# A change to a kernel

A Trainium2 kernel in raw Bass. Each change is traced through the code before it is run; then its result is given, and at the end why.

## The inputs

From the reference program:

~~~python
kernel_name = 'mk_seq_postln_d1_jaxref_r8_fe6ef7'
_drawn_inputs = setup_inputs
def setup_inputs(seed: int=0):
    np.random.seed(seed)
    _w = jnp.asarray
    def _L0_attn_setup():
        import jax, jax.numpy as jnp
        import numpy as np
        D = 128
        H = 16
        DH = D // H
        key = jax.random.key(seed)
        ks = jax.random.split(key, 7)
        s = 0.02
        return {'z': jax.random.normal(ks[0], (8, 128, D), dtype=jnp.float32), 'ln_w': jnp.ones((D,), dtype=jnp.float32), 'ln_b': jnp.zeros((D,), dtype=jnp.float32), 'W_qkv': jax.random.normal(ks[1], (D, 3 * D), dtype=jnp.float32) * s, 'b_qkv': jnp.zeros((3 * D,), dtype=jnp.float32), 'W_proj': jax.random.normal(ks[2], (D, D), dtype=jnp.float32) * s, 'b_proj': jnp.zeros((D,), dtype=jnp.float32)}
    _L0_attn_in = _L0_attn_setup()
    def _L0_ffn_setup():
        import jax, jax.numpy as jnp
        import numpy as np
        D = 128
        N_EXP = 8
        TOP_K = 1
        key = jax.random.key(seed)
        ks = jax.random.split(key, 7)
        s = 0.02
        return {'x': jax.random.normal(ks[0], (4, 256, D), jnp.float32), 'gate_w': jax.random.normal(ks[1], (D, N_EXP), jnp.float32) * s, 'gate_b': jnp.zeros((N_EXP,), jnp.float32), 'w1': jax.random.normal(ks[2], (N_EXP, D, 4 * D), jnp.float32) * s, 'b1': jnp.zeros((N_EXP, 4 * D), jnp.float32), 'w2': jax.random.normal(ks[3], (N_EXP, 4 * D, D), jnp.float32) * s, 'b2': jnp.zeros((N_EXP, D), jnp.float32)}
    _L0_ffn_in = _L0_ffn_setup()
    _d = {'L0_attn_z': _L0_attn_in['z'], 'L0_attn_ln_w': _L0_attn_in['ln_w'], 'L0_attn_ln_b': _L0_attn_in['ln_b'], 'L0_attn_W_qkv': _L0_attn_in['W_qkv'], 'L0_attn_b_qkv': _L0_attn_in['b_qkv'], 'L0_attn_W_proj': _L0_attn_in['W_proj'], 'L0_attn_b_proj': _L0_attn_in['b_proj'], 'L0_ffn_gate_w': _L0_ffn_in['gate_w'], 'L0_ffn_gate_b': _L0_ffn_in['gate_b'], 'L0_ffn_w1': _L0_ffn_in['w1'], 'L0_ffn_b1': _L0_ffn_in['b1'], 'L0_ffn_w2': _L0_ffn_in['w2'], 'L0_ffn_b2': _L0_ffn_in['b2']}
    _x0 = _d['L0_attn_z']
    _d['L0_attn_z'] = jax.random.normal(jax.random.fold_in(jax.random.key(seed), 1), (8, 512, 128), dtype=_x0.dtype)
    del _x0
    return _d
def setup_inputs(seed=0):
    import zlib
    import numpy as np
    out = dict(_drawn_inputs(seed))
    spreads = {'L0_attn_ln_w': (1.0, 0.6),
     'L0_attn_ln_b': (0.0, 0.8),
     'L0_attn_b_qkv': (0.0, 0.665),
     'L0_attn_b_proj': (0.0, 0.1),
     'L0_ffn_gate_b': (0.0, 0.5),
     'L0_ffn_b1': (0.0, 0.8),
     'L0_ffn_b2': (0.0, 0.474)}
    factors = {'L0_attn_W_qkv': 8.0,
     'L0_attn_W_proj': 4.265,
     'L0_ffn_gate_w': 3.063,
     'L0_ffn_w1': 5.991,
     'L0_ffn_w2': 5.461}
    for name, (base, spread) in spreads.items():
        noise = np.random.default_rng([zlib.crc32(name.encode()), seed]).standard_normal(out[name].shape)
        drawn = base * np.exp(spread * noise) if base else spread * noise
        out[name] = jnp.asarray(drawn.astype(out[name].dtype))
    for name, factor in factors.items():
        out[name] = (out[name] * factor).astype(out[name].dtype)
    return out
~~~

## The kernel

This version passes the check below. Parts that the changes do not touch are left out, as marked.

~~~python
import concourse.bass as bass
from concourse import mybir
from contextlib import ExitStack
F32 = mybir.dt.float32
BF16 = mybir.dt.bfloat16
I32 = mybir.dt.int32
U32 = mybir.dt.uint32
ALU = mybir.AluOpType
ACT = mybir.ActivationFunctionType
AX = mybir.AxisListType
P = 128
B, S, D = 8, 512, 128
H, DH = 16, 8
E, FF = 8, 512
QB = S // P
TILES = B * QB
GRP = 4
NG = H // GRP
UNITS = B * NG
PARTS = 3
ROWS = PARTS * PARTS * DH
KROWS = 96
HW = 32
EPS = 1e-5
SCALE = DH ** -0.5
ROW = D + 2
CAP = TILES * P + P
STEP = 8
NT = -(-(TILES + E - 1) // STEP) * STEP
GROUP = 4
# ... lines 31 to 37 left out
IN_RANGE = "the table is made of these values"
ROUND = 1.5 * 2.0 ** 23
def build(nc, z, ln_w, ln_b, w_qk, w_v, b_qk, b_v, w_proj, b_proj, gate_w, gate_b, w1, b1t, w2, b2, out):
    ctx = ExitStack()
    with ctx:
        def sb(name, shape, dt=F32):
            return ctx.enter_context(nc.sbuf_tensor(name, shape, dt))
# ... lines 45 to 48 left out
        routed = nc.dram_tensor("routed", (E * CAP, ROW), F32).ap()
        ident = sb("ident", [P, P])
        ident_b = sb("ident_b", [P, P], BF16)
        below = sb("below", [P, P], BF16)
        ones_b = sb("ones_b", [P, P], BF16)
        zero_rows = sb("zero_rows", [PARTS, S], BF16)
        one_rows = sb("one_rows", [PARTS, S], BF16)
        half = sb("half", [P, QB])
        ln_wc, ln_bc = sb("ln_wc", [P, 1]), sb("ln_bc", [P, 1])
        b_qkc = sb("b_qkc", [P, 2])
        wqk_sb = sb("wqk_sb", [P, 2 * D])
        wv_sb = sb("wv_sb", [P, D])
        bv_col = sb("bv_col", [P, 1])
        bv_rep = sb("bv_rep", [P, P])
        wp_sb = sb("wp_sb", [P, D])
        bp_sb = sb("bp_sb", [P, D])
        gw_sb = sb("gw_sb", [P, E])
        gb_sb = sb("gb_sb", [P, E])
        w1_sb = sb("w1_sb", [P, E * WCOLS])
        w2_sb = sb("w2_sb", [P, E * FC * D])
        x_sb = sb("x_sb", [P, TILES, D])
        v_all = sb("v_all", [P, TILES, D])
        mv = sb("mv", [P, TILES, 2])
        ve = sb("ve", [P, TILES])
        rstd = sb("rstd", [P, TILES])
        zstats = sb("zstats", [P, TILES, 6])
        zn = sb("zn", [P, 2, QB, D])
        znT = sb("znT", [P, 2, S])
        rest = sb("rest", [P, 2, 2, S])
        parts = sb("parts", [P, 2, 2, PARTS, S], BF16)
        qs = sb("qs", [KROWS, NG, GRP, S], BF16)
        ks = sb("ks", [KROWS, NG, GRP, S], BF16)
        vs = sb("vs", [P, NG, QB, GRP, HW])
# ... lines 82 to 86 left out
        oT = sb("oT", [P, NG, S])
# ... lines 88 to 99 left out
        onehot = sb("onehot", [P, QB, E], BF16)
        ranks = sb("ranks", [P, 2, QB, E])
        base = sb("base", [P, QB + 1, E])
# ... lines 103 to 109 stand in the diff
        pad_row = sb("pad_row", [P, ROW])
        count, tiles_of, ends0, ends1, weight_of = (sb(n, [1, E]) for n in
                                                    ("count", "tiles_of", "ends0", "ends1", "weight_of"))
        after, after_w = sb("after", [1, NT, E - 1]), sb("after_w", [1, NT, E - 1])
# ... lines 114 to 121 left out
        res = oT[:, 0:2].rearrange("p h (k d) -> p h k d", d=D)
        final = oT[:, 2:4].rearrange("p h (k d) -> p h k d", d=D)
        fstats = sb("fstats", [P, 2, GROUP, 6])
        fmean, fvar, frstd, fshift = (sb(n, [P, GROUP]) for n in ("fmean", "fvar", "frstd", "fshift"))
        res_number = sb("res_number", [P, GROUP], I32)
# ... lines 127 to 138 stand in the diff
            chosen_ok xT_ok xTc_ok mm1_ok gelu_ok mm2_ok yb_ok res_ok number_ok fstat_ok
            fmom_link frstd_ok final_ok""".split()
        sm = {n: sem(n) for n in names}
        pr = {n: [sem(f"{n}{k}") for k in range(2)] for n in
              "zn_ok zT_ok znT_ok q_ok k_ok v_ok hi_ok rest_ok mid_ok lo_ok v_all_ok".split()}
        z_in = [sem(f"z_in{b}") for b in range(B)]
        rows_in = [sem(f"rows_in{k}") for k in range(STEP)]
        loaded = [sem(f"unit_loaded{g}") for g in range(NG)]
        mrow_in = [sem(f"mrow_in{g}") for g in range(NG)]
        parts_out = [sem(f"parts_out{k}") for k in range(2)]
# ... lines 149 to 158 stand in the diff
            sq, dif, dd, both = (mom[:, k, :] for k in range(4))
            eng.tensor_tensor(sq, st[:, :, 2], st[:, :, 5], ALU.add).then_inc(sem_, 1)
            eng.tensor_tensor(dif, st[:, :, 1], st[:, :, 4], ALU.subtract).then_inc(sem_, 1)
            eng.tensor_tensor(both, st[:, :, 1], st[:, :, 4], ALU.add).then_inc(sem_, 1)
            eng.wait_ge(sem_, before + 3)
            eng.tensor_scalar(mean, both, 0.5, None, ALU.mult).then_inc(sem_, 1)
            eng.tensor_tensor(dd, dif, dif, ALU.mult).then_inc(sem_, 1)
            eng.wait_ge(sem_, before + 5)
            eng.tensor_scalar(dd, dd, 0.25, EPS, ALU.mult, ALU.add).then_inc(sem_, 1)
            eng.wait_ge(sem_, before + 6)
            eng.tensor_scalar(sq, sq, 1.0 / D, None, ALU.mult).then_inc(sem_, 1)
            eng.wait_ge(sem_, before + 7)
            eng.tensor_tensor(var, dd, sq, ALU.add).then_inc(sem_, 1)
        MOMENTS = 8
        @block.sync
        def _(sp):
# ... lines 175 to 200 stand in the diff
                                 .rearrange("o r j n -> (o r) j n")).then_inc(loaded[g], 16)
                    sp.dma_start(ks[r, g], k_parts[bass.ds(b, 1), s * DH:(s + PARTS) * DH,
                                                   GRP * g:GRP * (g + 1), :]
                                 .rearrange("o r j n -> (o r) j n")).then_inc(loaded[g], 16)
            def mrow_out(v, g):
                sp.wait_ge(sm["mrow_ok"], v + 1)
# ... lines 207 to 220 stand in the diff
            def slots(b, first, last, later, stored):
                for g in range(NG):
                    s = NG * b + g
# ... lines 224 to 235 stand in the diff
                        sp.wait_ge(sm["later_lo"], 2 * b)
                        store_parts(b + 1, 0)
            slots(0, True, False, True, False)
            w1e = w1_sb[:, :].rearrange("p (e c) -> p e c", e=E)
            sp.dma_start(w1e[:, :, 0:FF], w1.rearrange("e d f -> d e f"))\
              .then_inc(sm["moe_weights"], 16)
            sp.dma_start(w2_sb[:, :].rearrange("p (e c d) -> p (e c) d", e=E, d=D),
                         w2.rearrange("e (c f) d -> f (e c) d", f=P)).then_inc(sm["moe_weights"], 16)
            sp.dma_start(w1e[:, :, B1:B2], b1t).then_inc(sm["moe_weights"], 16)
            sp.dma_start(w1e[:, :, B2:WCOLS], b2.rearrange("(o e) d -> o e d", o=1).to_broadcast([P, E, D]))\
              .then_inc(sm["moe_weights"], 16)
            with sp.Fori(1, B - 2) as b:
                slots(b, False, False, True, True)
            slots(B - 2, False, False, False, True)
            slots(B - 1, False, True, False, False)
            def first_row(i):
                return nc.values_load(table[0:1, 0, bass.ds(i, 1)], engines=(mybir.EngineType.SP,), min_val=0,
# ... lines 253 to 260 stand in the diff
                for k in range(STEP):
                    at = first_row(STEP * (r + 1) + k)
                    sp.wait_ge(sm["fstat_ok"], STEP * r + k + 1)
                    load_rows(k, at)
            for h in range(2):
                sp.wait_ge(stored[h], 16 * NT // 2)
        @block.gpsimd
        def _(pool):
            pool.memset(ident[:, :], 0.0).then_inc(sm["ident_ok"], 1)
            pool.memset(ones_b[:, :], 1.0).then_inc(sm["ident_ok"], 1)
            pool.memset(half[:, :], -0.5)
            pool.wait_ge(sm["ident_ok"], 2)
            pool.affine_select(out=ident[:, :], in_=ident[:, :], compare_op=ALU.not_equal, fill=1.0, base=0,
# ... lines 274 to 281 stand in the diff
                pool.tensor_scalar(ve[:, r], mv[:, r, 1], EPS, None, ALU.add).then_inc(sm["ve_ok"], 1)
                pool.wait_ge(sm["ve_ok"], b + 1)
# ... lines 284 to 294 stand in the diff
                pool.iota(numbers[:, at:at + pat[0][1]], pattern=pat, base=start, channel_multiplier=ch)\
                    .then_inc(sm["consts2"], 1)
            pool.iota(token_i[:, :], pattern=[[P, QB]], base=0, channel_multiplier=1).then_inc(sm["consts2"], 1)
            pool.wait_ge(sm["consts2"], 6)
            pool.tensor_copy(numbers_f[:, :], numbers[:, :]).then_inc(sm["numbers_ok"], 1)
            pool.tensor_copy(token[:, :], token_i[:, :]).then_inc(sm["numbers_ok"], 1)
            pool.memset(pad_row[:, 0:D + 1], 0.0)
            pool.memset(pad_row[:, D + 1:ROW].bitcast(I32), FAR).then_inc(sm["numbers_ok"], 1)
            pool.wait_ge(sm["numbers_ok"], 3)
            pool.tensor_copy(base[:, QB, :], numbers_f[:, 0:E]).then_inc(sm["ranks_copied"], 1)
            pool.tensor_copy(y_sb[:, :, D + 1].bitcast(I32), token[:, :]).then_inc(sm["token_ok"], 1)
            def values(b, g):
# ... lines 307 to 313 stand in the diff
            pool.wait_ge(pr["v_all_ok"][1], 1)
            for b in range(2, B):
# ... lines 316 to 324 left out
            def twice(a):
                xb = x_sb[:, QB * (a + 2):QB * (a + 3), :]
                pool.wait_ge(sm["later_zn"], a + 1)
                pool.tensor_tensor(xb, xb, xb, ALU.add).then_inc(sm["later_twice"], 1)
                pool.wait_ge(sm["later_twice"], a + 1)
                pool.tensor_tensor(xb, xb, bp_sb[:, :].rearrange("p (o d) -> p o d", o=1)
                                   .to_broadcast([P, QB, D]), ALU.add).then_inc(sm["later_zb"], 1)
            def later_rests(a):
                for side in range(2):
                    pool.wait_ge(sm["later_hi"], 2 * a + side + 1)
# ... lines 335 to 348 left out
            def split_maxima(v):
# ... lines 350 to 356 left out
                pool.tensor_tensor(negm_r[:, :, :], m, hi, ALU.subtract).then_inc(sm["nm_link"], 1)
# ... lines 358 to 360 left out
                pool.tensor_tensor(lo, negm_r[:, :, :], mid, ALU.subtract).then_inc(sm["nm_ok"], 1)
            def norm_of(ob):
                pool.wait_ge(sm["ystat_ok"], QB * (ob + 1))
# ... lines 364 to 370 stand in the diff
                    pool.wait_ge(sm["place_link"], PL * ob + n)
                pool.wait_ge(sm["ranks_copied"], ob + 2)
                link(pool.tensor_copy(base[:, 0, :], base[:, QB, :]), 1)
                for t in range(QB):
                    link(pool.tensor_tensor(base[:, t + 1, :], base[:, t, :], ranks[:, 1, t, :], ALU.add), t + 2)
                link(pool.tensor_tensor(place[:, :, :], base[:, 0:QB, :], ranks[:, 0, :, :], ALU.add), QB + 2)
                link(pool.tensor_tensor(place[:, :, :], place[:, :, :], onehot[:, :, :], ALU.mult), QB + 3)
# ... lines 378 to 388 stand in the diff
                    .then_inc(sm["token_link"], 1)
                if nb < B - 1:
                    pool.wait_ge(sm["routed_out"], 16 * QB * nb)
                pool.wait_ge(sm["token_link"], nb)
                pool.tensor_copy(rows_of(nb)[:, :, D + 1].bitcast(I32), token[:, :]).then_inc(sm["token_ok"], 1)
            def slots(b, first, last, later):
                for g in range(NG):
                    if not (last and g == NG - 1):
                        split_maxima(NG * b + g + 1)
                    if not (first and g == 0) and not (last and g > 0):
# ... lines 399 to 405 stand in the diff
                    if g == 2:
                        if not first:
# ... lines 408 to 413 left out
                        later_lows(b)
            split_maxima(0)
# ... lines 416 to 431 stand in the diff
                moments(pool, fstats[:, h], fmean[:, :], fvar[:, :], sm["fmom_link"], (MOMENTS + 2) * n)
                pool.wait_ge(sm["fmom_link"], (MOMENTS + 2) * n + MOMENTS)
                pool.tensor_tensor(frstd[:, :], fvar[:, :], half[:, :], ALU.pow).then_inc(sm["fmom_link"], 1)
                pool.wait_ge(sm["fmom_link"], (MOMENTS + 2) * n + MOMENTS + 1)
# ... lines 436 to 443 stand in the diff
                        .then_inc(stored[h], 16)
            for n in range(NT // GROUP):
                store(n)
        @block.vector
        def _(dve):
            V = nc.vector
            def z_stats(b):
                dve.wait_ge(z_in[b], 16)
                for t in range(QB):
                    V.bn_stats(zstats[:, QB * b + t, :], x_sb[:, QB * b + t, :]).then_inc(sm["stat_link"], 1)
                dve.wait_ge(sm["stat_link"], QB * b + QB)
# ... lines 455 to 488 stand in the diff
            for b in range(2):
                xb = x_sb[:, QB * b:QB * (b + 1), :]
# ... lines 491 to 497 stand in the diff
                    dve.wait_ge(sm["nm_ok"], v - 1)
                dve.wait_ge(sm["max_ok"], n + 1)
# ... lines 500 to 502 left out
            def row_sums(ob, qb):
# ... lines 504 to 506 left out
                V.reciprocal(rec[:, :], by_head[:, :, DH]).then_inc(sm["rec_ok"], 1)
            def normalise(ob, qb):
                o = by_head
                dve.wait_ge(sm["rec_ok"], QB * ob + qb + 1)
                V.tensor_tensor(o_sb[:, qb, :].rearrange("p (h d) -> p h d", d=DH), o[:, :, 0:DH],
                                rec[:, :].rearrange("p (h o) -> p h o", o=1).to_broadcast([P, H, DH]),
                                ALU.mult).then_inc(sm["norm_ok"], 1)
# ... lines 514 to 554 left out
                V.tensor_reduce(total[:, :], ex[:, :, :], AX.X, ALU.add).then_inc(sm["total_ok"], 1)
# ... lines 556 to 560 left out
            def slots(b, first, last, later):
                for g in range(NG):
                    s = NG * b + g
                    more = not (last and g >= 2)
                    for kc in range(QB):
# ... lines 566 to 585 left out
                        if not first and (g, kc) in PROJECT_AT:
                            if PROJECT_AT[g, kc] == 0:
                                dve.wait_ge(sm["token_ok"], b)
                                dve.wait_ge(sm["later_zb"], b if not last else b - 1)
                            residual(b - 1, PROJECT_AT[g, kc], y_sb)
                    if not first and g == 3:
                        weight(b - 1, y_sb)
            for v in range(2):
# ... lines 594 to 602 stand in the diff
            slots(B - 2, False, False, False)
            slots(B - 1, False, True, False)
            ob = B - 1
# ... lines 606 to 615 left out
            def link(op):
                links[0] += 1
                op.then_inc(sm["route_link"], 1)
# ... lines 619 to 625 stand in the diff
            link(V.tensor_scalar(ends1[:, :], ends0[:, :], ROUND, None, ALU.add))
            link(V.tensor_scalar(tiles_of[:, :], ends1[:, :], -ROUND, None, ALU.add))
# ... lines 628 to 648 left out
            dve.wait_ge(sm["moe_weights"], 64)
            def choose(i, k):
                e = nc.values_load(table[0:1, 1, bass.ds(i, 1)], engines=(mybir.EngineType.DVE,), min_val=0,
                                   max_val=E - 1, skip_runtime_bounds_check_because=IN_RANGE)
                if not (isinstance(i, int) and i < GROUP):
                    dve.wait_ge(sm["gelu_ok"], i - GROUP + 1)
                    dve.wait_ge(sm["yb_ok"], i - GROUP + 1)
                V.tensor_copy(chosen[:, k % GROUP, :], w1_sb[:, bass.ds(e * WCOLS, WCOLS)])\
                 .then_inc(sm["chosen_ok"], 1)
            def add_bias(i, k, r):
                dve.wait_ge(rows_in[k], 16 * (r + 1))
                dve.wait_ge(sm["mm2_ok"], i + 1)
                V.tensor_tensor(yb[:, k % 2, :], ps[:, 4 + k % 2, 0:D], chosen[:, k % GROUP, B2:WCOLS], ALU.add)\
                 .then_inc(sm["yb_ok"], 1)
            def combine(i, k, r):
                h, c = k // GROUP, k % GROUP
                dve.wait_ge(sm["yb_ok"], i + 1)
                V.scalar_tensor_tensor(out=res[:, h, c, :], in0=yb[:, k % 2, :], scalar=rows[:, k, D:D + 1],
                                       in1=rows[:, k, 0:D], op0=ALU.mult, op1=ALU.add).then_inc(sm["res_ok"], 1)
                V.tensor_copy(res_number[:, c:c + 1], rows[:, k, D + 1:ROW].bitcast(I32)).then_inc(sm["number_ok"], 1)
                if c == GROUP - 1:
                    if not (isinstance(r, int) and r == 0):
                        dve.wait_ge(stored[h], 16 * GROUP * r)
# ... lines 672 to 674 left out
                V.bn_stats(fstats[:, h, c, :], res[:, h, c, :]).then_inc(sm["fstat_ok"], 1)
# ... lines 676 to 690 left out
            steps(NT // STEP - 1, False, True)
            add_bias(NT - 1, STEP - 1, NT // STEP - 1)
            combine(NT - 1, STEP - 1, NT // STEP - 1)
# ... lines 694 to 717 stand in the diff
                if not (isinstance(s, int) and s == 0 and kc < 2):
                    act.wait_ge(sm["pv_ok"], QB * s + kc - 1)
                k = GRP * (kc % 2) + 2 * jp
                A.activation(probs[:, k:k + 2, :], ps[:, 2 * jp:2 * jp + 2, :], ACT.Exp, scale=SCALE)\
                 .then_inc(sm["exp_ok"], 1)
            def copy_pv(s, g, b=None):
# ... lines 724 to 726 left out
                A.activation(oT[:, g, :], ps[:, 6, :], ACT.Copy).then_inc(sm["pv_copied"], 1)
            def copy_mrow(v):
                act.wait_ge(sm["mT_ok"], v + 1)
                A.activation(mrow[:, :], ps[0:PARTS * GRP, MISC, :], ACT.Copy).then_inc(sm["mrow_ok"], 1)
            def copy_oT(ob, qb):
                act.wait_ge(sm["oT_ok"], QB * ob + qb + 1)
                A.activation(oT_sb[:, :], ps[:, MISC, 0:P], ACT.Copy).then_inc(sm["oT_copied"], 1)
            def copy_x1T(ob):
                act.wait_ge(sm["x1T_ok"], ob + 1)
                A.activation(x1T[:, :], ps[:, MISC, :], ACT.Copy).then_inc(sm["x1T_copied"], 1)
# ... lines 737 to 739 left out
            def later_znT(a):
                act.wait_ge(sm["later_zT"], a + 1)
                A.activation(znT[:, 0, :], ps[:, MISC, :], ACT.Identity, bias=ln_bc[:, 0:1],
                             scale=ln_wc[:, 0:1]).then_inc(sm["later_znT"], 1)
# ... lines 744 to 797 left out
            slots(B - 2, False, False, False)
            slots(B - 1, False, True, False)
            copy_pv(UNITS - 1, NG - 1)
            for qb in range(QB):
# ... lines 802 to 807 stand in the diff
                    act.wait_ge(sm["mm1_ok"], i - 1)
                A.activation(xT[:, k % 2, :], ps[:, 0, 0:P], ACT.Copy).then_inc(sm["xTc_ok"], 1)
            def gelu(i, k):
# ... lines 811 to 813 left out
                for c in range(FC):
                    last = A.activation(hidT[:, k % 2, P * c:P * (c + 1)], ps[:, 1 + k % 2, P * c:P * (c + 1)],
                                        ACT.Gelu, bias=chosen[:, k % GROUP, B1 + c:B1 + c + 1])
                last.then_inc(sm["gelu_ok"], 1)
# ... lines 818 to 826 stand in the diff
                    if not (last and k >= STEP - 2):
# ... lines 828 to 834 stand in the diff
            copy_xT(1, 1)
            gelu(0, 0)
            steps(0, True, False)
            with act.Fori(1, NT // STEP - 1) as r:
# ... lines 839 to 842 left out
        def _(pe):
            T = nc.tensor
            pe.wait_ge(sm["ident_ok"], 5)
            for par in range(2):
                pe.wait_ge(pr["zn_ok"][par], 1)
# ... lines 848 to 859 stand in the diff
                                    wv_sb[:, :], start=True, stop=True)
                last.then_inc(pr["v_ok"][par], 1)
            pe.wait_ge(sm["bv_ok"], 1)
            T.matmul(ps[:, 0, 0:D], bv_rep[:, :], wp_sb[:, :], start=True, stop=True).then_inc(sm["bias_ok"], 1)
            for par in range(2):
# ... lines 865 to 873 stand in the diff
                    pe.wait_ge(sm["max_used"], n - 1)
                T.matmul(ps[:, 4 + qb % 2, :], qs[:, g, j, P * qb:P * (qb + 1)], ks[:, g, j, :],
# ... lines 876 to 894 left out
            def maxima_to_rows(v):
                pe.wait_ge(sm["nm_ok"], v + 1)
                for qb in range(QB):
                    last = T.matmul(ps[0:PARTS * GRP, MISC, P * qb:P * (qb + 1)],
                                    negm_p[:, qb].rearrange("p a j -> p (a j)"), ident_b[:, :],
                                    start=True, stop=True)
                last.then_inc(sm["mT_ok"], 1)
# ... lines 902 to 1016 left out
            def slots(b, first, last, later):
                for g in range(NG):
# ... lines 1019 to 1021 left out
                    if more:
                        pe.wait_ge(loaded[(g + 2) % NG], LOAD * (b + (g + 2) // NG + 1))
# ... lines 1024 to 1026 left out
                    for kc in range(QB):
# ... lines 1028 to 1037 left out
                        elif not (first and g == 0):
                            pv(s - 1, (g - 1) % NG, QB - 1)
                        ahead(kc, 3)
# ... lines 1041 to 1050 stand in the diff
            slots(B - 2, False, False, False)
            slots(B - 1, False, True, False)
            ob = B - 1
            pv(UNITS - 1, NG - 1, QB - 1)
            pe.wait_ge(sm["ranks_copied"], ob + 1)
# ... lines 1056 to 1060 left out
            pe.wait_ge(sm["y_ok"], TILES)
# ... lines 1062 to 1065 left out
            pe.wait_ge(sm["moe_weights"], 64)
            def expert_of(i):
                return nc.values_load(table[0:1, 1, bass.ds(i, 1)], engines=(mybir.EngineType.PE,), min_val=0,
                                      max_val=E - 1, skip_runtime_bounds_check_because=IN_RANGE)
# ... lines 1070 to 1136 left out
~~~

## The check

Each version is built for the chip and then run in the instruction-level simulator with its race detector on. The run must end, and the outputs must be finite and agree with the reference within bounds. A version can fail by a data race, a semaphore race, a deadlock, NaN or inf, wrong values, a read of memory that it has not written, or a refusal by the build. The simulator fills memory that was never written with NaN and refuses most reads of bytes that still belong to an earlier tile.

## Change 1, to the kernel above

~~~diff
--- before.py
+++ after.py
@@ -103,7 +103,7 @@
         place = sb("place", [P, QB, E])
         slot = sb("slot", [P, 2, QB], U32)
         token = sb("token", [P, QB])
-        pad_slot = sb("pad_slot", [P, E], U32)
+        pad_at = sb("pad_at", [1, E], I32)
         numbers = sb("numbers", [P, 2 * E + 1 + 2 * NT], I32)
         numbers_f = sb("numbers_f", [P, 2 * E + 1 + 2 * NT])
         token_i = sb("token_i", [P, QB], I32)
@@ -127,12 +127,12 @@
         out_number = sb("out_number", [P, 2, GROUP], I32)
         ps = ctx.enter_context(nc.psum_tensor("ps", [P, 8, 512], F32))
         MISC = 7
-        names = """consts consts2 weights moe_weights ident_ok stat_link stat_ok ve_ok rstd_ok ones_in bv_ok
+        names = """consts consts2 cleared qk_weights weights moe_weights ident_ok stat_link stat_ok ve_ok rstd_ok ones_in bv_ok
             bias_ok bias_added
             max_ok max_used nm_link nm_ok mT_ok mrow_ok pair_ok exp_ok vs_ok pv_ok pv_copied
             tr_ok rec_ok norm_ok oT_ok oT_copied proj_ok y_ok ystat_ok mom_link yrstd_ok x1_ok
             x1T_ok x1T_copied logits_ok lg_ok top_ok shifted_ok is_top_ok cand_ok found_ok onehot_ok ex_ok
-            total_ok weight_ok ranks_ok ranks_copied place_link token_link token_ok slot_ok pads_ok
+            total_ok weight_ok ranks_ok ranks_copied place_link token_link token_ok pads_ok pads_out
             link numbers_ok route_link table_ok routed_out
             later_zn later_twice later_zb later_zT later_znT later_q later_k later_qk_copied later_hi later_rest
             later_mid later_lo later_v
@@ -149,10 +149,16 @@
         stored = [sem(f"stored{h}") for h in range(2)]
         LOAD = 16 * 7
         STORE = 16 * 3
-        NP = 10
         block = ctx.enter_context(nc.Block())
         def rows_of(ob):
             return y_last if isinstance(ob, int) and ob == B - 1 else y_sb
+        def store_pads(eng, engine, experts):
+            eng.wait_ge(sm["pads_ok"], 1)
+            eng.wait_ge(sm["numbers_ok"], 3)
+            for e in experts:
+                at = nc.values_load(pad_at[0:1, e:e + 1], engines=(engine,), min_val=0, max_val=E * CAP - P,
+                                    skip_runtime_bounds_check_because=IN_RANGE)
+                eng.dma_start(routed[bass.ds(at, P), :], pad_row[:, :]).then_inc(sm["pads_out"], 16)
         def heads(rows_):
             return rows_[:, :].rearrange("p (o n) -> p o n", o=1).to_broadcast([PARTS, GRP, S])
         def moments(eng, st, mean, var, sem_, before):
@@ -175,26 +181,30 @@
             zt = z.rearrange("(t p) d -> p t d", p=P)
             col = lambda a: a.rearrange("(p o) -> p o", o=1)
             row = lambda a: a.rearrange("(o n) -> o n", o=1).to_broadcast([P, a.shape[0]])
-            for b in range(B):
+            def load_z(b):
                 sp.dma_start(x_sb[:, QB * b:QB * (b + 1), :], zt[:, QB * b:QB * (b + 1), :]).then_inc(z_in[b], 16)
-                if b == 1:
-                    with nc.allow_non_contiguous_dma(reason="a few columns of parameters"):
-                        for dst, src in ((ln_wc[:, :], col(ln_w)), (ln_bc[:, :], col(ln_b)),
-                                         (b_qkc[:, :], b_qk.rearrange("(s p) -> p s", p=P)),
-                                         (wqk_sb[:, :], w_qk), (wv_sb[:, :], w_v), (bv_col[:, :], col(b_v)),
-                                         (wp_sb[:, :], w_proj), (bp_sb[:, :], row(b_proj)),
-                                         (gw_sb[:, :], gate_w), (gb_sb[:, :], row(gate_b))):
-                            sp.dma_start(dst, src).then_inc(sm["weights"], 16)
+            load_z(0)
+            with nc.allow_non_contiguous_dma(reason="a few columns of parameters"):
+                for dst, src in ((ln_wc[:, :], col(ln_w)), (ln_bc[:, :], col(ln_b)),
+                                 (b_qkc[:, :], b_qk.rearrange("(s p) -> p s", p=P)), (wqk_sb[:, :], w_qk)):
+                    sp.dma_start(dst, src).then_inc(sm["qk_weights"], 16)
+                load_z(1)
+                for dst, src in ((wv_sb[:, :], w_v), (bv_col[:, :], col(b_v)), (wp_sb[:, :], w_proj),
+                                 (bp_sb[:, :], row(b_proj)), (gw_sb[:, :], gate_w), (gb_sb[:, :], row(gate_b))):
+                    sp.dma_start(dst, src).then_inc(sm["weights"], 16)
+            for b in range(2, B):
+                load_z(b)
             def store_parts(b, par):
                 sp.dma_start(q_parts[bass.ds(b, 1)].rearrange("o (t d) h n -> (o d h) t n", t=PARTS),
                              parts[:, par, 0]).then_inc(parts_out[par], 16)
                 kd = k_parts[bass.ds(b, 1)].rearrange("o (t d) h n -> (o d h) t n", t=5)
                 sp.dma_start(kd[:, 0:PARTS, :], parts[:, par, 1]).then_inc(parts_out[par], 16)
                 sp.dma_start(kd[:, PARTS:5, :], parts[:, par, 1, 0:2]).then_inc(parts_out[par], 16)
-            def load(b, g, parts_stored=None):
+            def zeros(g):
                 sp.dma_start(qs[ROWS:ROWS + PARTS, g, :, :], heads(zero_rows)).then_inc(loaded[g], 16)
-                if parts_stored is not None:
-                    parts_stored()
+            def ones(g):
+                sp.dma_start(ks[ROWS:ROWS + PARTS, g, :, :], heads(one_rows)).then_inc(sm["ones_in"], 16)
+            def load(b, g):
                 for s in range(PARTS):
                     r = slice(s * PARTS * DH, (s + 1) * PARTS * DH)
                     sp.dma_start(qs[r, g], q_parts[bass.ds(b, 1), :, GRP * g:GRP * (g + 1), :]
@@ -207,14 +217,19 @@
                 for a in range(PARTS):
                     sp.dma_start(qs[ROWS + a:ROWS + a + 1, g, :, :], mrow[GRP * a:GRP * (a + 1), :])\
                       .then_inc(mrow_in[g], 16)
-            sp.wait_ge(sm["consts"], 5)
-            for g in range(NG):
-                sp.dma_start(ks[ROWS:ROWS + PARTS, g, :, :], heads(one_rows)).then_inc(sm["ones_in"], 16)
+            sp.wait_ge(sm["consts"], 4)
+            ones(0)
+            zeros(0)
             sp.wait_ge(pr["lo_ok"][0], 2)
             store_parts(0, 0)
             sp.wait_ge(parts_out[0], STORE)
-            for g in range(3):
-                load(0, g)
+            load(0, 0)
+            sp.wait_ge(sm["cleared"], 2)
+            for g in range(1, NG):
+                ones(g)
+                if g < 3:
+                    zeros(g)
+                    load(0, g)
             sp.wait_ge(pr["lo_ok"][1], 2)
             store_parts(1, 1)
             mrow_out(0, 0)
@@ -224,12 +239,13 @@
                     if not (last and g > 0):
                         if not (first and g == 0):
                             sp.wait_ge(sm["pair_ok"], 2 * QB * s)
-                        if g == 1 and first:
-                            load(b + 1, 0, lambda: sp.wait_ge(parts_out[1], STORE))
-                        elif g == 1:
-                            load(b + 1, 0, lambda: sp.wait_ge(parts_out[0], STORE * (b + 1)))
-                        else:
-                            load(b + (g + 3) // NG, (g + 3) % NG)
+                        zeros((g + 3) % NG)
+                        if g == 1:
+                            if first:
+                                sp.wait_ge(parts_out[1], STORE)
+                            else:
+                                sp.wait_ge(parts_out[0], STORE * (b + 1))
+                        load(b + (g + 3) // NG, (g + 3) % NG)
                     if not (last and g == NG - 1):
                         mrow_out(s + 1, (g + 1) % NG)
                     if g == 0 and stored:
@@ -253,8 +269,10 @@
                                       max_val=E * CAP - P, skip_runtime_bounds_check_because=IN_RANGE)
             def load_rows(k, at):
                 sp.dma_start(rows[:, k, :], routed[bass.ds(at, P), :]).then_inc(rows_in[k], 16)
+            store_pads(sp, mybir.EngineType.SP, range(E // 2))
             sp.wait_ge(sm["table_ok"], 1)
-            sp.wait_ge(sm["routed_out"], 16 * (TILES + E))
+            sp.wait_ge(sm["routed_out"], 16 * TILES)
+            sp.wait_ge(sm["pads_out"], 16 * E)
             for k in range(STEP):
                 load_rows(k, first_row(k))
             with sp.Fori(0, NT // STEP - 1) as r:
@@ -274,8 +292,6 @@
                                pattern=[[-1, P]], channel_multiplier=1).then_inc(sm["ident_ok"], 1)
             pool.affine_select(out=below[:, :], in_=ones_b[:, :], compare_op=ALU.is_gt, fill=0.0, base=0,
                                pattern=[[1, P]], channel_multiplier=-1).then_inc(sm["ident_ok"], 1)
-            pool.wait_ge(sm["ident_ok"], 4)
-            pool.tensor_copy(ident_b[:, :], ident[:, :]).then_inc(sm["ident_ok"], 1)
             def rstd_of(b):
                 r = slice(QB * b, QB * (b + 1))
                 pool.wait_ge(sm["stat_ok"], b + 1)
@@ -284,11 +300,18 @@
                 pool.tensor_tensor(rstd[:, r], ve[:, r], half[:, :], ALU.pow).then_inc(sm["rstd_ok"], 1)
             rstd_of(0)
             rstd_of(1)
+            pool.wait_ge(sm["rstd_ok"], 2)
+            for t in (qs, ks):
+                pool.memset(t[64:KROWS, 1:NG, :, :].rearrange("p g j n -> p (g j n)").bitcast(U32), 0)\
+                    .then_inc(sm["cleared"], 1)
+            pool.wait_ge(sm["cleared"], 2)
+            pool.memset(vs[:, :, :, :, :], 0.0).then_inc(sm["cleared"], 1)
+            pool.wait_ge(sm["cleared"], 3)
+            pool.memset(vs[:, :, :, :, DH:DH + 1], 1.0).then_inc(sm["cleared"], 1)
             for side in range(2):
-                for par in range(2):
-                    pool.wait_ge(pr["mid_ok"][par], side + 1)
-                    pool.tensor_tensor(parts[:, par, side, 2], rest[:, par, side], parts[:, par, side, 1],
-                                       ALU.subtract).then_inc(pr["lo_ok"][par], 1)
+                pool.wait_ge(pr["mid_ok"][1], side + 1)
+                pool.tensor_tensor(parts[:, 1, side, 2], rest[:, 1, side], parts[:, 1, side, 1],
+                                   ALU.subtract).then_inc(pr["lo_ok"][1], 1)
             pool.memset(token[:, :], 0.0)
             for at, pat, start, ch in ((0, [[CAP, E]], 0, 0), (E, [[-1, E]], E, 0), (2 * E, [[0, 1]], 0, 1),
                                        (2 * E + 1, [[P, NT]], 0, 0), (2 * E + 1 + NT, [[1, NT]], 0, 0)):
@@ -307,7 +330,7 @@
                 src = v_all[:, QB * b:QB * (b + 1), GRP * DH * g:GRP * DH * (g + 1)]
                 pool.tensor_copy(vs[:, g, :, :, 0:DH], src.rearrange("p c (j d) -> p c j d", d=DH))\
                     .then_inc(sm["vs_ok"], 1)
-            pool.wait_ge(sm["consts"], 5)
+            pool.wait_ge(sm["cleared"], 4)
             pool.wait_ge(pr["v_all_ok"][0], 1)
             for g in range(NG):
                 values(0, g)
@@ -364,7 +387,7 @@
                 moments(pool, ystats, ymean[:, :], yvar[:, :], sm["mom_link"], MOMENTS * ob)
                 pool.wait_ge(sm["mom_link"], MOMENTS * (ob + 1))
                 pool.tensor_tensor(yrstd[:, :], yvar[:, :], half[:, :], ALU.pow).then_inc(sm["yrstd_ok"], 1)
-            def route(ob):
+            def slots_of(ob):
                 PL = QB + 7
                 def link(op, n):
                     op.then_inc(sm["place_link"], 1)
@@ -378,11 +401,13 @@
                 for n, w in ((4, 4), (5, 2), (6, 1)):
                     link(pool.tensor_tensor(place[:, :, 0:w], place[:, :, 0:w], place[:, :, w:2 * w], ALU.add),
                          QB + n)
-                link(pool.tensor_copy(slot[:, ob % 2, :], place[:, :, 0]), QB + 7)
+                link(pool.tensor_copy(slot[:, ob % 2, :], place[:, :, 0]), PL)
+            def scatter(ob):
                 pool.wait_ge(sm["weight_ok"], ob + 1)
                 pool.wait_ge(sm["x1_ok"], ob + 1)
                 for t in range(QB):
-                    pool.indirect_dma_start(routed[:, :], bass.IndirectOffsetOnAxis(ap=slot[:, ob % 2, t:t + 1], axis=0),
+                    pool.indirect_dma_start(routed[:, :],
+                                            bass.IndirectOffsetOnAxis(ap=slot[:, ob % 2, t:t + 1], axis=0),
                                             rows_of(ob)[:, t, :], None).then_inc(sm["routed_out"], 16)
             def next_numbers(nb):
                 pool.tensor_scalar(token[:, :], token[:, :], float(S), None, ALU.add)\
@@ -399,7 +424,8 @@
                         pool.wait_ge(sm["pv_ok"], QB * (NG * b + g))
                         values(b if g == 0 else b + 1, (g - 1) % NG)
                     if g == 0 and b > 1:
-                        route(b - 2)
+                        slots_of(b - 2)
+                        scatter(b - 2)
                         next_numbers(b - 1)
                     if g == 1 and later:
                         later_zn(b)
@@ -416,16 +442,12 @@
             for b in range(B):
                 slots(b, b == 0, b == B - 1, b < B - 2)
             next_numbers(B - 1)
-            route(B - 2)
+            slots_of(B - 2)
             norm_of(B - 1)
             x1_of(B - 1)
-            route(B - 1)
-            pool.tensor_scalar(pad_slot[:, :], base[:, QB, :], numbers_f[:, 2 * E:2 * E + 1], None, ALU.add)\
-                .then_inc(sm["pads_ok"], 1)
-            pool.wait_ge(sm["pads_ok"], 1)
-            for e in range(E):
-                pool.indirect_dma_start(routed[:, :], bass.IndirectOffsetOnAxis(ap=pad_slot[:, e:e + 1], axis=0),
-                                        pad_row[:, :], None).then_inc(sm["routed_out"], 16)
+            scatter(B - 2)
+            slots_of(B - 1)
+            scatter(B - 1)
             def store(n):
                 h = n % 2
                 pool.wait_ge(sm["fstat_ok"], GROUP * (n + 1))
@@ -436,8 +458,8 @@
                 pool.tensor_tensor(fshift[:, :], fmean[:, :], frstd[:, :], ALU.mult).then_inc(sm["fmom_link"], 1)
                 pool.wait_ge(sm["fmom_link"], (MOMENTS + 2) * (n + 1))
                 pool.tensor_scalar(fshift[:, :], fshift[:, :], -1.0, None, ALU.mult).then_inc(sm["frstd_ok"], 1)
-                pool.wait_ge(sm["final_ok"], n + 1)
                 for k in range(GROUP):
+                    pool.wait_ge(sm["final_ok"], GROUP * n + k + 1)
                     pool.indirect_dma_start(
                         out[:, :], bass.IndirectOffsetOnAxis(ap=out_number[:, h, k:k + 1].bitcast(U32), axis=0),
                         final[:, h, k, :], None, bounds_check=TILES * P - 1, oob_is_err=False)\
@@ -455,34 +477,36 @@
                 for t in range(QB):
                     last = V.bn_aggr(mv[:, QB * b + t, :], zstats[:, QB * b + t, :])
                 last.then_inc(sm["stat_ok"], 1)
-            def zn_of(b, k):
-                for t in range(QB):
-                    last = V.tensor_scalar(zn[:, k, t, :], x_sb[:, bass.ds(QB * b + t, 1), :]
-                                           .rearrange("p o d -> p (o d)"), mv[:, bass.ds(QB * b + t, 1), 0],
-                                           rstd[:, bass.ds(QB * b + t, 1)], ALU.subtract, ALU.mult)
+            def zn_of(b):
+                for t in range(QB):
+                    n = QB * b + t
+                    last = V.tensor_scalar(zn[:, b, t, :], x_sb[:, n, :], mv[:, n, 0:1], rstd[:, n:n + 1],
+                                           ALU.subtract, ALU.mult)
                 return last
+            V.memset(zero_rows[:, :], 0.0).then_inc(sm["consts"], 1)
+            V.memset(one_rows[:, :], 1.0).then_inc(sm["consts"], 1)
+            for t in (qs, ks):
+                V.memset(t[64:KROWS, 0, :, :].rearrange("p j n -> p (j n)").bitcast(U32), 0)\
+                 .then_inc(sm["consts"], 1)
             z_stats(0)
             z_stats(1)
-            V.memset(zero_rows[:, :], 0.0).then_inc(sm["consts"], 1)
-            V.memset(one_rows[:, :], 1.0).then_inc(sm["consts"], 1)
             for b in range(2):
                 dve.wait_ge(sm["rstd_ok"], b + 1)
-                zn_of(b, b).then_inc(pr["zn_ok"][b], 1)
-            for t in (qs, ks):
-                V.memset(t[64:KROWS, :, :, :].rearrange("p g j n -> p (g j n)").bitcast(U32), 0)\
-                 .then_inc(sm["consts"], 1)
-            dve.wait_ge(sm["weights"], 16 * NP)
+                zn_of(b).then_inc(pr["zn_ok"][b], 1)
+            dve.wait_ge(sm["weights"], 16 * 6)
             V.tensor_copy(bv_rep[:, :], bv_col[:, :].to_broadcast([P, P])).then_inc(sm["bv_ok"], 1)
-            for side, name in ((0, "q_ok"), (1, "k_ok")):
-                for par in range(2):
+            for par in range(2):
+                for side, name in ((0, "q_ok"), (1, "k_ok")):
                     dve.wait_ge(pr[name][par], 1)
                     dve.wait_ge(pr["hi_ok"][par], side + 1)
                     V.scalar_tensor_tensor(
                         out=rest[:, par, side], in0=ps[:, 2 + 2 * side + par, :], scalar=b_qkc[:, side:side + 1],
                         in1=parts[:, par, side, 0], op0=ALU.add, op1=ALU.subtract).then_inc(pr["rest_ok"][par], 1)
-            V.memset(vs[:, :, :, :, :], 0.0).then_inc(sm["link"], 1)
-            dve.wait_ge(sm["link"], 1)
-            V.memset(vs[:, :, :, :, DH:DH + 1], 1.0).then_inc(sm["consts"], 1)
+                if par == 0:
+                    for side in range(2):
+                        dve.wait_ge(pr["mid_ok"][par], side + 1)
+                        V.tensor_tensor(parts[:, par, side, 2], rest[:, par, side], parts[:, par, side, 1],
+                                        ALU.subtract).then_inc(pr["lo_ok"][par], 1)
             dve.wait_ge(sm["bias_ok"], 1)
             V.tensor_tensor(bp_sb[:, :], ps[:, 0, 0:D], bp_sb[:, :], ALU.add).then_inc(sm["bias_added"], 1)
             dve.wait_ge(sm["bias_added"], 1)
@@ -491,7 +515,8 @@
                 V.scalar_tensor_tensor(out=xb, in0=xb, scalar=2.0, in1=bp_sb[:, :]
                                        .rearrange("p (o d) -> p o d", o=1).to_broadcast([P, QB, D]),
                                        op0=ALU.mult, op1=ALU.add)
-            z_stats(2)
+            for b in range(2, B):
+                z_stats(b)
             def maximum(v, par, j, qb):
                 n = GRP * QB * v + QB * j + qb
                 if j == 0 and qb == 0 and not (isinstance(v, int) and v < 2):
@@ -594,9 +619,6 @@
                 for j in range(GRP):
                     for qb in range(QB):
                         maximum(v, v, j, qb)
-                    if (v, j) == (1, 0):
-                        for b in range(3, B):
-                            z_stats(b)
             slots(0, True, False, True)
             with dve.Fori(1, B - 2) as b:
                 slots(b, False, False, True)
@@ -619,7 +641,8 @@
                 dve.wait_ge(sm["route_link"], links[0])
             first_row = numbers_f[0:1, 2 * E + 1:2 * E + 1 + NT]
             tile_no = numbers_f[0:1, 2 * E + 1 + NT:]
-            dve.wait_ge(sm["pads_ok"], 1)
+            dve.wait_ge(sm["place_link"], (QB + 7) * (B - 1) + QB + 1)
+            V.tensor_copy(pad_at[:, :], base[0:1, QB, :]).then_inc(sm["pads_ok"], 1)
             link(V.tensor_tensor(count[:, :], base[0:1, QB, :], numbers_f[0:1, 0:E], ALU.subtract))
             c0 = count[:, :]
             link(V.tensor_scalar(ends0[:, :], c0, 1.0 / P, (P - 1) / (2.0 * P), ALU.mult, ALU.add))
@@ -694,24 +717,36 @@
         @block.scalar
         def _(act):
             A = nc.scalar
-            act.wait_ge(sm["weights"], 16 * NP)
-            for par in range(2):
+            act.wait_ge(sm["ident_ok"], 4)
+            A.activation(ident_b[:, :], ident[:, :], ACT.Copy).then_inc(sm["ident_ok"], 1)
+            act.wait_ge(sm["qk_weights"], 16 * 4)
+            def first_znT(par):
                 act.wait_ge(pr["zT_ok"][par], 1)
                 A.activation(znT[:, par, :], ps[:, par, :], ACT.Identity, bias=ln_bc[:, 0:1],
                              scale=ln_wc[:, 0:1]).then_inc(pr["znT_ok"][par], 1)
-            for side, name in ((0, "q_ok"), (1, "k_ok")):
-                for par in range(2):
-                    act.wait_ge(pr[name][par], 1)
-                    A.activation(parts[:, par, side, 0], ps[:, 2 + 2 * side + par, :], ACT.Identity,
-                                 bias=b_qkc[:, side:side + 1]).then_inc(pr["hi_ok"][par], 1)
-                for par in range(2):
-                    act.wait_ge(pr["rest_ok"][par], side + 1)
-                    A.activation(parts[:, par, side, 1], rest[:, par, side], ACT.Copy)\
-                     .then_inc(pr["mid_ok"][par], 1)
-            for par in range(2):
+            def first_hi(par, side):
+                act.wait_ge(pr[("q_ok", "k_ok")[side]][par], 1)
+                A.activation(parts[:, par, side, 0], ps[:, 2 + 2 * side + par, :], ACT.Identity,
+                             bias=b_qkc[:, side:side + 1]).then_inc(pr["hi_ok"][par], 1)
+            def first_mid(par, side):
+                act.wait_ge(pr["rest_ok"][par], side + 1)
+                A.activation(parts[:, par, side, 1], rest[:, par, side], ACT.Copy).then_inc(pr["mid_ok"][par], 1)
+            def first_values(par):
                 act.wait_ge(pr["v_ok"][par], 1)
                 A.activation(v_all[:, QB * par:QB * (par + 1), :].rearrange("p c d -> p (c d)"),
                              ps[:, 6 + par, :], ACT.Copy).then_inc(pr["v_all_ok"][par], 1)
+            first_znT(0)
+            first_znT(1)
+            first_hi(0, 0)
+            first_hi(0, 1)
+            first_mid(0, 0)
+            first_mid(0, 1)
+            first_hi(1, 0)
+            first_hi(1, 1)
+            first_mid(1, 0)
+            first_mid(1, 1)
+            first_values(0)
+            first_values(1)
             def exps(s, kc, jp):
                 n = 2 * QB * s + 2 * kc + jp
                 act.wait_ge(sm["pair_ok"], n + 1)
@@ -802,6 +837,7 @@
                 copy_oT(B - 1, qb)
             copy_x1T(B - 1)
             gate_exp(B - 1)
+            store_pads(act, mybir.EngineType.Activation, range(E // 2, E))
             def copy_xT(i, k):
                 act.wait_ge(sm["xT_ok"], i + 1)
                 if not (isinstance(i, int) and i < 2):
@@ -818,9 +854,8 @@
             def finish(n, h):
                 act.wait_ge(sm["frstd_ok"], n + 1)
                 for k in range(GROUP):
-                    last = A.activation(final[:, h, k, :], res[:, h, k, :], ACT.Identity,
-                                        scale=frstd[:, k:k + 1], bias=fshift[:, k:k + 1])
-                last.then_inc(sm["final_ok"], 1)
+                    A.activation(final[:, h, k, :], res[:, h, k, :], ACT.Identity, scale=frstd[:, k:k + 1],
+                                 bias=fshift[:, k:k + 1]).then_inc(sm["final_ok"], 1)
             def steps(r, first, last):
                 for k in range(STEP):
                     i = STEP * r + k
@@ -828,7 +863,7 @@
                         copy_xT(i + 2, (k + 2) % STEP)
                     if not (last and k == STEP - 1):
                         gelu(i + 1, (k + 1) % STEP)
-                    if k % GROUP == GROUP - 2 and not (first and k < GROUP):
+                    if k % GROUP == GROUP - 1 and not (first and k < GROUP):
                         n = (STEP // GROUP) * r + k // GROUP - 1
                         finish(n, (k // GROUP - 1) % 2)
             copy_xT(0, 0)
@@ -848,12 +883,13 @@
                 for t in range(QB):
                     last = T.transpose(ps[:, par, P * t:P * (t + 1)], zn[:, par, t, :], ident[:, :])
                 last.then_inc(pr["zT_ok"][par], 1)
-            pe.wait_ge(sm["weights"], 16 * NP)
-            for side, name in ((0, "q_ok"), (1, "k_ok")):
-                for par in range(2):
-                    pe.wait_ge(pr["znT_ok"][par], 1)
+            pe.wait_ge(sm["qk_weights"], 16 * 4)
+            for par in range(2):
+                pe.wait_ge(pr["znT_ok"][par], 1)
+                for side, name in ((0, "q_ok"), (1, "k_ok")):
                     T.matmul(ps[:, 2 + 2 * side + par, :], wqk_sb[:, D * side:D * (side + 1)],
                              znT[:, par, :], start=True, stop=True).then_inc(pr[name][par], 1)
+            pe.wait_ge(sm["weights"], 16 * 6)
             for par in range(2):
                 for t in range(QB):
                     last = T.matmul(ps[:, 6 + par, P * t:P * (t + 1)], znT[:, par, P * t:P * (t + 1)],
@@ -865,9 +901,7 @@
                 pe.wait_ge(pr["rest_ok"][par], 2)
                 pe.wait_ge(pr["hi_ok"][par], 2)
                 pe.wait_ge(pr["v_all_ok"][par], 1)
-            pe.wait_ge(sm["bias_added"], 1)
-            pe.wait_ge(sm["consts"], 5)
-            pe.wait_ge(sm["ones_in"], 16 * NG)
+            pe.wait_ge(sm["consts"], 4)
             def maximum_scores(v, g, j, qb):
                 n = GRP * QB * v + QB * j + qb
                 if not (isinstance(n, int) and n < 2):
@@ -1041,10 +1075,15 @@
                         after_pv(b, g, kc, first, last, later)
             for v in range(2):
                 pe.wait_ge(loaded[v], LOAD)
+                if v == 1:
+                    pe.wait_ge(sm["cleared"], 2)
                 for j in range(GRP):
                     for qb in range(QB):
                         maximum_scores(v, v, j, qb)
-            maxima_to_rows(0)
+                    if (v, j) == (1, 0):
+                        pe.wait_ge(sm["bias_added"], 1)
+                        maxima_to_rows(0)
+            pe.wait_ge(sm["ones_in"], 16 * NG)
             slots(0, True, False, True)
             with pe.Fori(1, B - 2) as b:
                 slots(b, False, False, True)
~~~

### Trace

1. Hunks in order.
 - `pad_slot` [P,E] U32 becomes `pad_at` [1,E] I32.
 - Semaphores: `cleared`, `qk_weights` and `pads_out` come, `slot_ok` goes.
 - `store_pads` is new: register-addressed DMAs on SP and ACT.
 - SP: weights split 4 + 6 around `load_z(1)`; `zeros` leaves `load`; group 0 loads first.
 - SP end: waits 16*TILES on `routed_out` and 16*E on `pads_out`.
 - Pool: the `ident_b` copy leaves; memsets of qs/ks groups 1..3 and of vs arrive; only par 1 lows stay.
 - Pool: `route` splits into `slots_of`/`scatter`; `final_ok` is waited per tile.
 - DVE: group 0 memsets, par 0 lows, all `z_stats` early, `pad_at`.
 - ACT: `ident_b`, reordered prologue, `final_ok` per tile, `finish` moved from k%4==2 to k%4==3.
 - PE: par-outer q/k; waits on `bias_added` and `ones_in` moved later.

2. Pads. `slots_of(ob)` makes 1+4+1+1+3+1 = 11 links, so `PL` = 11 holds. DVE waits 11*7+5 = 82: base copy plus four adds of block 7, so `base[:, QB]` is final and nothing rewrites it. `pad_at` is a converting copy, then `pads_ok`. `pad_row` is covered by `numbers_ok` 3, since its first memset precedes the incrementing one on Pool. Row ranges: tokens end at base-1, pads take base..base+127, and CAP has P spare rows, so scatters and pads write disjoint rows. SP waits 128 on `pads_out`, the sum of all eight DMAs. Nothing bad here.

3. Does ACT's `store_pads` close a cycle? It follows `gate_exp(B-1)`, which `weight_ok` needs. `pads_ok` needs Pool's `slots_of(7)`, after `scatter(6)`, which wants `weight_ok` 7 and `x1_ok` 7. None of that lies behind ACT's wait in printed code. `slot` half 0 is rewritten by `slots_of(6)` after `next_numbers(6)` waited 16*4*6, so block 4's reads are done.

4. Weights. `b_qkc` is now counted in `qk_weights`, while DVE waits only `weights` 96. DVE's read in the rest step follows `hi_ok`, incremented by ACT after `qk_weights` 64, so it is ordered. PE waits 64 before wqk_sb and 96 before wv_sb and wp_sb.

5. Prologue banks. q0=2, k0=4, q1=3, k1=5, v=6,7, znT=0,1. ACT reads bank 2 in `first_hi(0,0)`, DVE after `hi_ok`; ACT then reads bank 4. `rest_ok` and `mid_ok` reach 1 then 2 per parity in side order. Bank 0's bias product follows `znT_ok[0]`. `bias_added` is waited before `maxima_to_rows(0)`; the scores before that use banks 4 and 5 only, so bank 0 is safe until slots.

6. Clears. DVE gives `consts` 4, Pool gives `cleared` 4. SP waits `consts` 4 before group 0 and `cleared` 2 before groups 1..3; PE waits `cleared` 2 for v=1; `values` waits `cleared` 4. `ident_ok` gets 4 from Pool and 1 from ACT, and PE waits 5. Each zeroed range has a writer before its first reader.

7. `ones_in`. Question: what orders `ones(0)` before PE's first read of ks rows 72..74? The write is `sp.dma_start(ks[ROWS:ROWS + PARTS, g, :, :], heads(one_rows)).then_inc(sm["ones_in"], 16)`. The read is `T.matmul(..., qs[:, g, j, ...], ks[:, g, j, :]`, with all 96 partitions. PE waits `loaded[v]` 112 = zeros + 6 part loads, which does not count `ones`. `pe.wait_ge(sm["ones_in"], 16 * NG)` now stands after all 32 maximum scores. No printed SP wait covers `ones_in`. The Trainium skill's DMA page says DMAs issued on one queue or engine are not ordered and that the author's ordering is the completion semaphore. `ones` and `zeros` have like shapes, so they may share SDMA engines, and the strongly ordered increment of `zeros` could follow the data of `ones` on the chip; that is a side effect of shape, not a wait on this DMA. Values survive, as qs rows 72..74 are zero and ks holds 0 or 1. As accesses, the write and the read have no semaphore between them, for g=0 and again for g=1.

8. Early `maxima_to_rows(0)` at (1,0). It needs `nm_ok` 1, hence 16 maxima by DVE; DVE runs these freely, having finished its z_stats, so Pool's rstd loop also ends. `mrow_out(0,0)` then overwrites qs rows 72..74 of group 0 only after all v=0 scores. No cycle.

9. `finish`. Question: is res still protected from the next round? ACT at step k issues `copy_xT(i+2)`, `gelu(i+1)`, then `finish`. Before, finish for n=2r-1 ran at k=2, after gelu(8r+3) and before gelu(8r+4). Now it runs at k=3, after gelu(8r+4). It reads `res[:, 1, 0..3]`.

10. DVE's next write of those bytes is combine(8r+4): k=4, h=1, c=0, `out=res[:, h, c, :]`. Its printed waits are `yb_ok` i+1 and, through `add_bias`, `mm2_ok` i+1 and `rows_in`. mm2(8r+4) needs gelu(8r+4), which used to imply that finish(2r-1) had completed ahead of it on ACT's FIFO queue. Now gelu(8r+4) stands in front of finish, so it implies nothing. With r=1: finish(1) reads res[:,1,0] (tile 4), while combine(12) overwrites it once gelu(12) and its matmul are done.

11. Can another wait close it? `dve.wait_ge(stored[h], 16 * GROUP * r)` occurs only at c==3, after the write for c=0. At c=3 of h=0 it covers stored[0], which is n=2r-2. `choose(8r+8)` wants `gelu_ok` 8r+5, which is gelu(8r+4), still before finish. Lines 672 to 674 come after the res write. DVE's steps (676 to 690) are left out; a `final_ok` wait there, if any, would keep its old count while the semaphore now rises four per group, so it cannot be credited. For n=2r the twin is gelu(8r+8) before finish(2r) against combine(8r+8), h=0, c=0. A second unordered pair.

12. Remaining `final_ok`: Pool waits 4n+k+1 per DMA and ACT increments in order. `frstd` and `fshift` are rewritten by Pool only after final_ok 4n+4. That part holds.

13. Weighing: two pairs lack an ordering edge. First met is the `ones` DMA against the PE maximum scores at the start; second is combine against `finish` in the expert loop. Values at the first stay right; the second could spoil rows, though a race report would come before a comparison. No deadlock, build or unwritten-read fault was found. The forecast is a data race.

Verdict before the run: it fails with a data race (chance of passing: 10 in 100).

### Result

The version failed with a data race.

~~~text
RaceCondition: Single-core race (core 0)
WRITE(oT) without proper synchronization with prior op READ(oT) which is Activation instruction #480, but this WRITE is only synchronized with Activation instructions through #479.
Prior Instruction I-4512 : ACT Activation wait:S[frstd_ok]>=1 out=[dt.float32@oT_set+1024:[[2048, 128], [1, 128]]] in=[dt.float32@oT_set:[[2048, 128], [1, 128]], dt.float32@fshift_set:[[4, 128], [1, 1]], dt.float32@frstd_set:[[4, 128], [1, 1]], 0] func=ActivationFunctionType.Identity  update:S[final_ok]++1
Current Instruction I-3336 : DVE TensorScalarPtr wait:S[yb_ok]>=R[DVE_tmp_3313] out=[dt.float32@oT_set:[[2048, 128], [1, 128]]] in=[dt.float32@rest_set+1536:[[2048, 128], [1, 128]], dt.float32@probs_set+2704:[[4096, 128], [1, 1]], dt.float32@probs_set+2576:[[4096, 128], [1, 128]]] op0=AluOpType.mult reverse0=False op1=AluOpType.add reverse1=False apply_transpose=False is_tensor_scalar_addr=False is_scalar_tensor_tensor=True is_tensor_tensor_scan=False negate_second_output=False  update:S[res_ok]++1
~~~

## Trying a fix

Step 11 found this pair, with r=0. The read waiting `frstd_ok` >= 1 is finish(0) on `res[:, 0, 0]`; DVE I-3336 is combine(8), whose gelu chain reaches only Activation #479, just ahead of #480. Step 9's odd-n twin shares the slip; issuing `finish` before `gelu` mends both.

~~~diff
--- before.py
+++ after.py
@@ -862,9 +862,9 @@
                     if not (last and k >= STEP - 2):
                         copy_xT(i + 2, (k + 2) % STEP)
-                    if not (last and k == STEP - 1):
-                        gelu(i + 1, (k + 1) % STEP)
                     if k % GROUP == GROUP - 1 and not (first and k < GROUP):
                         n = (STEP // GROUP) * r + k // GROUP - 1
                         finish(n, (k // GROUP - 1) % 2)
+                    if not (last and k == STEP - 1):
+                        gelu(i + 1, (k + 1) % STEP)
             copy_xT(0, 0)
             copy_xT(1, 1)
~~~

With `finish` ahead of gelu(8r+4) or gelu(8r+8), the chain through `gelu_ok`, `mm2_ok` and `yb_ok` covers its reads of `res` before the overwriting combine. No count changes. A stall is unlikely: the finished group's statistics need only gelus already issued. Step 7's `ones_in` concern remains unpatched: the run went past those scores without a report, and an early count of 16 could race with later `ones` increments. A fault later in the expert loop is the main risk. Chance of passing: 86 in 100.

The patched version passed the check.

The pass confirms that `finish` ahead of `gelu` restores the order for both twins, which share one loop line; the patched version was not run on a chip. It cures the fault. `finish` keeps its place at the last step of a group, after `copy_xT`, but gives up its place behind `gelu`, so that `gelu` again waits behind Pool's `frstd_ok`. The run proves nothing about `ones_in` on a chip; that wait stays late.

## Why change 1 failed

Engines run in parallel, and only semaphores order them; the rule rests on the message and the Trainium skill's overview page. A semaphore on `gelu` also covers the activations that ACT's FIFO queue issued before it, and that issue order protected the passing kernel. `stored[h]` cannot stand in for it, since its wait comes only at c=3. A chip can be harmed: while `finish` waits on Pool's `frstd_ok`, DVE may overwrite the tile.

The trace in hindsight. Steps 9 to 11 decided it; step 11's twin, "`n=2r`", taken at r=0, is the reported pair, and the pair of step 10 is closed by the same move.

Step 13 is false in "First met is the `ones` DMA": the report came from the expert loop, and the patched version keeps the `ones_in` lines unchanged, so the check accepts them. The last sentence of step 7 and step 13's "two pairs" go too far with it. `zeros(g)` is issued after `ones(g)` on the same queue with the same shape, so by the DMA page both run on the same lowest-numbered SDMA engines. The strongly ordered increments of `zeros(g)`, which `loaded[g]` counts, land only after the data of `ones(g)`. This order rests on the equal shapes, and no run on a chip tests it.

Step 11 rested partly on DVE's left-out `steps`; the message confirms that no wait there helped. The link from `gelu_ok` to `mm2_ok`, on which step 10 and the patch rest, stands in PE's left-out lines; the message's #479 and the pass bear it out.

To carry over. When an instruction moves past another on an in-order engine, list which consumers of the other's semaphore relied on it to cover the moved instruction's reads and writes. Then check that each later conflicting access by another engine is still ordered after the moved instruction, by a chain of waits that starts at it, or, if it is a compute instruction, at a compute instruction or a drain issued behind it on its engine.
